# A change to a kernel

A Trainium2 kernel in Tile for eight cores. Each change is traced through the code before it is run; then its result is given, and at the end why.

## The inputs

From the reference program:

~~~python
kernel_name = 'mk_adaln_d1_jaxref_r8_c30d81'
~~~

The reference program's inputs, by name, type and shape, before any split over the cores:

~~~text
L0_attn_hidden_states: bfloat16 [16, 256, 256]
L0_attn_q_w: bfloat16 [2048, 256]
L0_attn_q_b: bfloat16 [2048]
L0_attn_k_w: bfloat16 [2048, 256]
L0_attn_k_b: bfloat16 [2048]
L0_attn_v_w: bfloat16 [2048, 256]
L0_attn_v_b: bfloat16 [2048]
L0_attn_a_w: bfloat16 [16, 256]
L0_attn_a_b: bfloat16 [16]
L0_attn_b_w: bfloat16 [16, 256]
L0_attn_b_b: bfloat16 [16]
L0_attn_og_w: bfloat16 [2048, 256]
L0_attn_o_w: bfloat16 [256, 2048]
L0_attn_o_b: bfloat16 [256]
L0_ffn_gate_w: bfloat16 [16, 256]
L0_ffn_w13: bfloat16 [16, 352, 256]
L0_ffn_w2: bfloat16 [16, 256, 176]
L0_ffn_sw13: bfloat16 [704, 256]
L0_ffn_sw2: bfloat16 [256, 352]
L0_c: bfloat16 [16, 256]
L0_wmod: bfloat16 [256, 1536]
~~~

## The kernel

This version passes the check below. Lines that stand in the diff are not repeated here, as marked.

~~~python
import math
import concourse.bass as bass
from concourse import mybir
F32 = mybir.dt.float32
BF = mybir.dt.bfloat16
AF = mybir.ActivationFunctionType
ALU = mybir.AluOpType
AX = mybir.AxisListType
C8 = ("core_a", "core_b", "hbm")
LN_EPS = 1e-5
NORM_FLOOR2 = (math.sqrt(128.0) * 1e-12) ** 2
PRE = 2.0 ** 16
TOPK_EPS = 1e-20
GROUPS = [list(range(8))]
def input_shard_spec():
    return {
        "L0_attn_hidden_states": (C8, None, None),
        "L0_attn_q_w": (C8, None),
        "L0_attn_k_w": (C8, None),
        "L0_attn_v_w": (C8, None),
        "L0_attn_og_w": (C8, None),
        "L0_attn_o_w": (None, C8),
        "L0_ffn_w13": (C8, None, None),
        "L0_ffn_w2": (C8, None, None),
        "L0_ffn_sw13": (C8, None),
        "L0_c": (C8, None),
    }
def kernel(tc, ins, outs):
    nc = tc.nc
    out = outs[0]
    x_d = ins["L0_attn_hidden_states"]
    PSUM = bass.MemoryType.PSUM
    from contextlib import ExitStack
    with ExitStack() as st:
        pool = lambda name, bufs=1, **kw: st.enter_context(tc.tile_pool(name=name, bufs=bufs, **kw))
        cst = pool("cst")
        wts = pool("wts")
        work = pool("work", 3)
        pp = pool("pp", 5, space=PSUM)
# ... lines 40 to 45 stand in the diff
        big = pool("big")
        KB = 1024
        stage_off = [48 * KB]
        def stage(shape, name):
            n = 2
            for d in shape[1:]:
                n *= d
            t = big.tile(shape, BF, name=name, offset=stage_off[0])
            stage_off[0] += -(-n // 32) * 32
            assert stage_off[0] <= 72 * KB
# ... lines 56 to 103 stand in the diff
                                pattern=[[1, 128]], channel_multiplier=-1)
        mask = cst.tile([128, 4, 128], BF, name="mask")
        nc.gpsimd.memset(mask[:], 1.0)
        nc.gpsimd.affine_select(out=mask[:], in_=mask[:], compare_op=ALU.is_ge, fill=0.0, base=0,
                                pattern=[[0, 4], [1, 128]], channel_multiplier=-1)
        nc.gpsimd.memset(mask[0:64, :, 64:128], 0.0)
        ones = cst.tile([128, 128], BF, name="ones")
        nc.gpsimd.memset(ones[:], 1.0)
        eps_t = cst.tile([128, 1], F32, name="eps_t")
        nc.gpsimd.memset(eps_t[:], LN_EPS)
        ln_pre = cst.tile([128, 1], F32, name="ln_pre")
        nc.gpsimd.memset(ln_pre[:], 0.5 * math.log(PRE))
        ev = {}
        for i, k in enumerate(("q", "k", "og", "v")):
            ev[k] = wts.tile([128, 2, 8, 256], BF, name="ev_" + k, offset=i * 8 * KB)
        ev["o"] = wts.tile([128, 8, 512], BF, name="ev_o", offset=32 * KB)
        ev["w13"] = wts.tile([128, 2, 8, 704], BF, name="ev_w13", offset=40 * KB)
# ... lines 121 to 141 stand in the diff
            if key in ("q", "k", "og", "v"):
                o = stage([128, 2, 256], "own_" + key)
                for a in range(2):
# ... lines 145 to 151 stand in the diff
                    for hp in range(2):
                        nc.tensor.transpose(ps[:, hp * 256 + a * 128:hp * 256 + a * 128 + 128],
                                            nat[key][:, a, hp * 128:hp * 128 + 128], ident[:])
                evac(o[:], ps[:, 0:512])
            own[key] = o
        def layer_norm_T(src, hT, sc1, sh, stats_tag):
            ps = tps("lnT")
            mv = work.tile([128, 4, 2], F32, name="mv", tag="mv")
            rs = work.tile([128, 4], F32, name="rs", tag="rs")
            xn = work.tile([128, 4, 256], BF, name="xn", tag="xn", bufs=1)
            for t in range(4):
# ... lines 163 to 170 stand in the diff
                for kh in range(2):
                    nc.tensor.transpose(ps[:, kh * 512 + t * 128:kh * 512 + t * 128 + 128],
                                        xn[:, t, kh * 128:kh * 128 + 128], ident[:])
            for b in range(2):
                for kh in range(2):
                    o = hT[:, kh, b * 256:b * 256 + 256]
                    i = ps[:, kh * 512 + b * 256:kh * 512 + b * 256 + 256]
                    if kh == 0:
                        nc.vector.tensor_scalar(out=o, in0=i, scalar1=sc1[:, kh, b:b + 1], scalar2=sh[:, kh, b:b + 1],
                                                op0=ALU.mult, op1=ALU.add)
                    else:
                        nc.scalar.activation(o, i, AF.Identity, scale=sc1[:, kh, b:b + 1], bias=sh[:, kh, b:b + 1])
        cT = cst.tile([128, 4, 2], BF, name="cT")
        modT = cst.tile([128, 8, 2], F32, name="modT")
        def mod_T(j0, dst0):
            ps = pp.tile([128, 512], F32, name="modps", tag="pp")
            for m in range(4):
                for i in range(4):
                    kh = i // 2
                    nc.tensor.matmul(ps[:, m * 2:m * 2 + 2], wmod[:, kh, j0 * 256 + m * 128:j0 * 256 + m * 128 + 128],
                                     cT[:, (i % 2) * 2 + kh, :], start=(i == 0), stop=(i == 3))
            nc.vector.tensor_copy(modT[:, dst0:dst0 + 2, :], ps[:, 0:4].rearrange("p (m b) -> p m b", b=2))
            nc.vector.tensor_scalar(out=modT[:, dst0 + 2:dst0 + 4, :], in0=ps[:, 4:8].rearrange("p (m b) -> p m b", b=2),
                                    scalar1=1.0, scalar2=None, op0=ALU.add)
        hT = cst.tile([128, 2, 512], BF, name="hT")
        with tc.collective(replica_groups=GROUPS, shared_outs=[ev[k][:] for k in ev], sems=8) as cc:
            sems = iter(cc.sems)
            def bcast(key, src, pat):
                s = next(sems)
                inc = cc.remote_dma_broadcast_einops(ev[key][:], src, remote_sem=s, repeat=pat)
                return s, inc, key
            PK = "R p k c -> S p k R c"
            PR = "R p c -> S p R c"
            pend = []
            tr_own("q")
            pend.append(bcast("q", own["q"][:], PK))
            ps = tps("smallT")
            for i in range(4):
                nc.tensor.transpose(ps[:, i * 2:i * 2 + 2], sc[:, i // 2, (i % 2) * 128:(i % 2) * 128 + 128], ident[0:2, 0:2])
            nc.vector.tensor_copy(cT[:].rearrange("p k b -> p (k b)"), ps[:, 0:8])
            mod_T(0, 0)
            layer_norm_T(x_sb, hT, modT[:, 2:4, :], modT[:, 0:2, :], "a")
            tr_own("k")
            pend.append(bcast("k", own["k"][:], PK))
            ps = tps("smallT2")
            nc.tensor.transpose(ps[:, 0:32], qkb[:], ident[0:32, 0:32])
            for kh in range(2):
                nc.tensor.transpose(ps[:, 32 + kh * 32:64 + kh * 32], bg[:, kh * 128:kh * 128 + 128], ident[0:32, 0:32])
            qkbT = cst.tile([128, 32], F32, name="qkbT")
            nc.vector.tensor_copy(qkbT[:], ps[:, 0:32])
            bgT = cst.tile([128, 2, 32], BF, name="bgT")
            nc.vector.tensor_copy(bgT[:].rearrange("p k c -> p (k c)"), ps[:, 32:96])
            tr_own("og")
# ... lines 224 to 275 stand in the diff
        def gate_mod():
            cB = cst.tile([128, 4, 2, 128], BF, name="cB")
            for b in range(2):
                nc.vector.tensor_copy(cB[:, :, b, :], cT[:, :, b:b + 1].to_broadcast([128, 4, 128]))
            for g, j in ((0, 2), (1, 5)):
                ps = pp.tile([128, 512], F32, name="gps", tag="pp")
                for b in range(2):
                    for i in range(4):
                        kh = i // 2
                        nc.tensor.matmul(ps[:, b * 256:b * 256 + 256], cB[:, (i % 2) * 2 + kh, b, :],
                                         wmod[:, kh, j * 256:j * 256 + 256], start=(i == 0), stop=(i == 3))
                sg = work.tile([128, 512], F32, name="sg", tag="sg", bufs=1)
                ab = work.tile([128, 512], F32, name="ab", tag="ab", bufs=1)
                nc.vector.tensor_scalar(out=sg[:], in0=ps[:], scalar1=0.0, scalar2=2.0, op0=ALU.is_ge, op1=ALU.mult)
                nc.scalar.activation(ab[:], ps[:], AF.Abs)
                nc.gpsimd.tensor_scalar(out=ab[:], in0=ab[:], scalar1=0.25, scalar2=None, op0=ALU.max)
# ... lines 292 to 358 stand in the diff
                psf = ps[:].rearrange("p h d -> p (h d)")
                nc.tensor.matmul(psf, ones[0:1, :], vb[:, hg * 512:hg * 512 + 512], start=True, stop=False)
                for kh in range(2):
                    nc.tensor.matmul(psf, hT[:, kh, t * 128:t * 128 + 128], wv[:, kh, hg * 512:hg * 512 + 512],
                                     start=False, stop=(kh == 1))
                nc.vector.tensor_tensor(out=gv[:, t, hg * 4:hg * 4 + 4, :], in0=ps[:],
                                        in1=sk[:, t, hg * 4:hg * 4 + 4].unsqueeze(2).to_broadcast([128, 4, 128]), op=ALU.mult)
            og = {}
            def do_s(h):
                ps = pp.tile([128, 512], F32, name="sT", tag="pp")
                for t in range(4):
                    sl = slice(t * 128, t * 128 + 128)
                    nc.tensor.matmul(ps[:, sl], kT[:, h, sl], qT[:, h, sl], start=True, stop=True)
                pT = big.tile([128, 512], BF, name="pT", tag="pT", bufs=3, offset=77 * KB)
                nc.vector.tensor_tensor(out=pT[:], in0=ps[:], in1=mask[:].rearrange("p t i -> p (t i)"), op=ALU.mult)
                return pT
            def do_av(h, pT):
                ps = pp.tile([128, 512], F32, name="oT", tag="pp")
                for t in range(4):
                    sl = slice(t * 128, t * 128 + 128)
                    nc.tensor.matmul(ps[:, sl], gv[:, t, h, :], pT[:, sl], start=True, stop=True)
                o = big.tile([128, 512], BF, name="og", tag="og", bufs=2, offset=80 * KB)
                nc.vector.tensor_tensor(out=o[:], in0=ps[:], in1=gT[:, h, :], op=ALU.mult)
                return o
            def do_oproj(h, o):
                for t in range(4):
                    nc.tensor.matmul(acc[t // 2][:, t % 2, :], o[:, t * 128:t * 128 + 128], wo[:, h, :],
                                     start=False, stop=(h == 15 and t % 2 == 1))
            for t in range(4):
                nc.tensor.matmul(acc[t // 2][:, t % 2, :], ones[0:1, :], ob[:], start=(t % 2 == 0), stop=False)
            for h in range(4):
                do_g(h)
            gate_mod()
            mod_T(3, 4)
            for t in range(4):
                do_v(t, 0)
            pend_pT = {}
            pend_o = {}
            for h in range(18):
                if h < 16:
                    if h + 4 < 16:
                        do_g(h + 4)
                        do_v(h % 4, h // 4 + 1)
                    pend_pT[h] = do_s(h)
                if 0 <= h - 1 < 16:
# ... lines 404 to 410 stand in the diff
                nc.vector.tensor_tensor(out=x1[:, 2 * b:2 * b + 2, :], in0=t1[:], in1=x_sb[:, 2 * b:2 * b + 2, :], op=ALU.add)
        if True:
            h2T = big.tile([128, 2, 512], BF, name="h2T", offset=64 * KB)
            layer_norm_T(x1, h2T, modT[:, 6:8, :], modT[:, 4:6, :], "b")
            psl = pmisc.tile([128, 4, 16], F32, name="psl", tag="misc")
            for t in range(4):
                for kh in range(2):
                    nc.tensor.matmul(psl[:, t, :], h2T[:, kh, t * 128:t * 128 + 128], bgT[:, kh, 16:32],
                                     start=(kh == 0), stop=(kh == 1))
            mx = cst.tile([128, 4], F32, name="mx")
# ... lines 421 to 428 stand in the diff
            em = cst.tile([128, 4, 16], F32, name="em")
            s6 = cst.tile([128, 4], F32, name="s6s")
            for t in range(4):
                nc.vector.max(out=t8[:, t, :], in_=e[:, t, :])
                nc.vector.scalar_tensor_tensor(out=em[:, t, :], in0=e[:, t, :], scalar=t8[:, t, 5:6], in1=e[:, t, :],
                                               op0=ALU.is_ge, op1=ALU.mult, accum_out=s6[:, t:t + 1])
            den = cst.tile([128, 4], F32, name="den")
            nc.vector.scalar_tensor_tensor(out=den[:], in0=z[:], scalar=TOPK_EPS, in1=s6[:], op0=ALU.mult, op1=ALU.add)
# ... lines 437 to 457 stand in the diff
                r, j = tiles[idx]
                n = 96 if j == 2 else 128
                if r == "s":
                    w, g0, u0 = s13T, j * 128, 352 + j * 128
                else:
                    w, g0, u0 = w13T, r * 704 + j * 128, r * 704 + 352 + j * 128
                pg = pp.tile([128, 512], F32, name="pg", tag="pp")
                pu = pp.tile([128, 512], F32, name="pu", tag="pp")
                for ps, c0 in ((pg, g0), (pu, u0)):
# ... lines 467 to 473 stand in the diff
                b = big.tile([128, 512], BF, name="b", tag="b", bufs=10, offset=70 * KB)
                nc.vector.tensor_tensor(out=b[0:n, :], in0=pu[0:n, :], in1=a[0:n, :], op=ALU.mult)
# ... lines 476 to 506 stand in the diff
~~~

## The check

Each version is built for the chip and then run in the instruction-level simulator with its race detector on. The run must end, and the outputs must be finite and agree with the reference within bounds. A version can fail by a data race, a semaphore race, a deadlock, NaN or inf, wrong values, a read of memory that it has not written, or a refusal by the build. The simulator fills memory that was never written with NaN and refuses most reads of bytes that still belong to an earlier tile. Tile gives a tile its slot at its first write; tiles of one tag take their slots in the order in which the code first writes them, while other ready work may be reordered; a deadlock over slots is found when the kernel is built. The race detector takes semaphore waits and drains, with what follows from them, as order. Queue order serves between TensorE's matmuls and transposes, except in the row-tile case below; on another engine it does not order a compute instruction's write after an earlier compute instruction's read, whatever the distance. It also counts as data races, when nothing orders them, two engines on one PSUM bank and 32-partition quadrant, reads included; two matmuls from different row tiles of one tiling mode into one bank and quadrant; and two Pool instructions in which different Q7 cores both read or both write the same 16 partitions, the cores being counted from each operand's start partition. A wait on an engine's compute instruction covers its earlier compute instructions. Most reads of SBUF or PSUM bytes last written under another tensor's name are refused, padding included.

## Change 1, to the kernel above

~~~diff
--- before.py
+++ after.py
@@ -40,6 +40,23 @@
         pacc = pool("pacc", 1, space=PSUM)
         pmisc = pool("pmisc", 1, space=PSUM)
         dr = pool("dr", 1, space=bass.MemoryType.DRAM)
+        def after(inst, dep, cls=mybir.DependencyClass.NoSync):
+            tc.add_manual_dep(inst.ins, dep.ins.name, mybir.DependencyInfo(cls, mybir.DependencyReason.DATA),
+                              reason="order")
+        tab = {"pre": None, "ops": []}
+        def table(name):
+            p = nc.scalar.preload_act_table_set(name)
+            for o in tab["ops"]:
+                after(p, o)
+            if tab["pre"] is not None:
+                after(p, tab["pre"])
+            tab["pre"], tab["ops"] = p, []
+        def act_t(*a, **k):
+            i = nc.scalar.activation(*a, **k)
+            after(i, tab["pre"])
+            tab["ops"].append(i)
+            return i
+        NLE, SILU = "natural_log_exp_and_others", "silu_and_others"
         x_sb = cst.tile([128, 4, 256], BF, name="x_sb")
         nc.sync.dma_start(out=x_sb[:], in_=x_d[:, :, :].rearrange("b (t p) f -> p (b t) f", p=128))
         nat = {}
@@ -56,48 +73,49 @@
             return t
         def load2(key, src, eng):
             t = stage([128, 2, 256], "nat_" + key)
-            eng.dma_start(out=t[:], in_=src[:, :].rearrange("(a p) f -> p a f", p=128))
             nat[key] = t
+            return eng.dma_start(out=t[:], in_=src[:, :].rearrange("(a p) f -> p a f", p=128))
         load2("q", ins["L0_attn_q_w"], nc.scalar)
         c_sb = cst.tile([2, 256], BF, name="c_sb")
         nc.sync.dma_start(out=c_sb[:], in_=ins["L0_c"][:, :])
         wmod = cst.tile([128, 2, 1536], BF, name="wmod")
         wmod_v = ins["L0_wmod"][:, :].rearrange("(k p) f -> p k f", p=128)
-        nc.sync.dma_start(out=wmod[:, :, 0:512], in_=wmod_v[:, :, 0:512])
+        nc.scalar.dma_start(out=wmod[:, :, 0:512], in_=wmod_v[:, :, 0:512])
         load2("k", ins["L0_attn_k_w"], nc.sync)
         qkb = cst.tile([32, 128], BF, name="qkb")
-        nc.sync.dma_start(out=qkb[0:16, :], in_=ins["L0_attn_q_b"][:].rearrange("(h d) -> h d", d=128))
-        nc.sync.dma_start(out=qkb[16:32, :], in_=ins["L0_attn_k_b"][:].rearrange("(h d) -> h d", d=128))
+        nc.gpsimd.dma_start(out=qkb[0:16, :], in_=ins["L0_attn_q_b"][:].rearrange("(h d) -> h d", d=128))
+        nc.gpsimd.dma_start(out=qkb[16:32, :], in_=ins["L0_attn_k_b"][:].rearrange("(h d) -> h d", d=128))
+        bg = cst.tile([32, 256], BF, name="bg")
+        nc.gpsimd.dma_start(out=bg[0:16, :], in_=ins["L0_attn_b_w"][:, :])
+        nc.gpsimd.dma_start(out=bg[16:32, :], in_=ins["L0_ffn_gate_w"][:, :])
+        bb = cst.tile([1, 16], BF, name="bb")
+        nc.gpsimd.dma_start(out=bb[:], in_=ins["L0_attn_b_b"][:].unsqueeze(0))
         load2("og", ins["L0_attn_og_w"], nc.sync)
         load2("v", ins["L0_attn_v_w"], nc.sync)
-        bg = cst.tile([32, 256], BF, name="bg")
-        nc.sync.dma_start(out=bg[0:16, :], in_=ins["L0_attn_b_w"][:, :])
-        nc.sync.dma_start(out=bg[16:32, :], in_=ins["L0_ffn_gate_w"][:, :])
+        late = []
+        late.append(load2("o", ins["L0_attn_o_w"], nc.sync))
         vb = cst.tile([1, 2048], BF, name="vb")
-        nc.sync.dma_start(out=vb[:], in_=ins["L0_attn_v_b"][:].unsqueeze(0))
+        late.append(nc.sync.dma_start(out=vb[:], in_=ins["L0_attn_v_b"][:].unsqueeze(0)))
         ob = cst.tile([1, 256], BF, name="ob")
-        nc.sync.dma_start(out=ob[:], in_=ins["L0_attn_o_b"][:].unsqueeze(0))
-        bb = cst.tile([1, 16], BF, name="bb")
-        nc.sync.dma_start(out=bb[:], in_=ins["L0_attn_b_b"][:].unsqueeze(0))
-        load2("o", ins["L0_attn_o_w"], nc.sync)
+        late.append(nc.sync.dma_start(out=ob[:], in_=ins["L0_attn_o_b"][:].unsqueeze(0)))
+        ns13 = stage([88, 256], "ns13")
+        late.append(nc.sync.dma_start(out=ns13[:], in_=ins["L0_ffn_sw13"][:, :]))
         n13 = stage([128, 6, 256], "n13")
         w13 = ins["L0_ffn_w13"]
-        nc.sync.dma_start(out=n13[:, 0:2, :], in_=w13[:, 0:128, :].rearrange("e p f -> p e f"))
-        nc.sync.dma_start(out=n13[:, 3:5, :], in_=w13[:, 176:304, :].rearrange("e p f -> p e f"))
+        late.append(nc.sync.dma_start(out=n13[:, 0:2, :], in_=w13[:, 0:128, :].rearrange("e p f -> p e f")))
+        late.append(nc.sync.dma_start(out=n13[:, 3:5, :], in_=w13[:, 176:304, :].rearrange("e p f -> p e f")))
         for e in range(2):
-            nc.sync.dma_start(out=n13[48 * e:48 * e + 48, 2, :], in_=w13[e, 128:176, :])
-            nc.sync.dma_start(out=n13[48 * e:48 * e + 48, 5, :], in_=w13[e, 304:352, :])
+            late.append(nc.sync.dma_start(out=n13[48 * e:48 * e + 48, 2, :], in_=w13[e, 128:176, :]))
+            late.append(nc.sync.dma_start(out=n13[48 * e:48 * e + 48, 5, :], in_=w13[e, 304:352, :]))
         n2 = stage([128, 2, 2, 128], "n2")
         n2t = stage([128, 2, 96], "n2t")
         for e in range(2):
             w2v = ins["L0_ffn_w2"][e].rearrange("(a p) i -> p a i", p=128)
-            nc.sync.dma_start(out=n2[:, :, e, :], in_=w2v[:, :, 0:128])
-            nc.sync.dma_start(out=n2t[:, :, 48 * e:48 * e + 48], in_=w2v[:, :, 128:176])
-        ns13 = stage([88, 256], "ns13")
-        nc.sync.dma_start(out=ns13[:], in_=ins["L0_ffn_sw13"][:, :])
+            late.append(nc.sync.dma_start(out=n2[:, :, e, :], in_=w2v[:, :, 0:128]))
+            late.append(nc.sync.dma_start(out=n2t[:, :, 48 * e:48 * e + 48], in_=w2v[:, :, 128:176]))
         ns2 = stage([128, 2, 352], "ns2")
-        nc.sync.dma_start(out=ns2[:], in_=ins["L0_ffn_sw2"][:, :].rearrange("(a p) i -> p a i", p=128))
-        nc.sync.dma_start(out=wmod[:, :, 512:1536], in_=wmod_v[:, :, 512:1536])
+        late.append(nc.sync.dma_start(out=ns2[:], in_=ins["L0_ffn_sw2"][:, :].rearrange("(a p) i -> p a i", p=128)))
+        late.append(nc.sync.dma_start(out=wmod[:, :, 512:1536], in_=wmod_v[:, :, 512:1536]))
         ident = cst.tile([128, 128], BF, name="ident")
         nc.gpsimd.memset(ident[:], 1.0)
         nc.gpsimd.affine_select(out=ident[:], in_=ident[:], compare_op=ALU.is_equal, fill=0.0, base=0,
@@ -121,21 +139,34 @@
         ev["w2"] = wts.tile([128, 8, 768], BF, name="ev_w2", offset=63 * KB)
         ev["s13"] = wts.tile([128, 2, 8, 88], BF, name="ev_s13", offset=75 * KB)
         sw2T = cst.tile([128, 3, 256], BF, name="sw2T")
+        wq = ev["q"][:].rearrange("p k r c -> p k (r c)")
+        wk = ev["k"][:].rearrange("p k r c -> p k (r c)")
+        wv = ev["v"][:].rearrange("p k r c -> p k (r c)")
+        wg = ev["og"][:].rearrange("p k r c -> p k (r c)")
+        wo = ev["o"][:].rearrange("p r (h o) -> p (r h) o", h=2)
+        w13T = ev["w13"][:].rearrange("p k r c -> p k (r c)")
+        w2T = ev["w2"][:].rearrange("p r (t o) -> p (r t) o", t=3)
+        s13T = ev["s13"][:].rearrange("p k r c -> p k (r c)")
         evac_i = [0]
         def evac(dst, src):
             evac_i[0] += 1
             if evac_i[0] % 2:
-                nc.vector.tensor_copy(dst, src)
-            else:
-                nc.scalar.copy(dst, src)
+                return nc.vector.tensor_copy(dst, src)
+            return nc.scalar.copy(dst, src)
         def tps(name="tp"):
             return pp.tile([128, 1024], BF, name=name, tag="pp")
+        warm = cst.tile([128, 512], BF, name="warm")
+        nc.vector.memset(warm[:], 0.0)
+        wps = pp.tile([128, 512], F32, name="wps", tag="pp")
+        for _ in range(6):
+            nc.tensor.matmul(wps[:], warm[:, 0:128], warm[:], start=True, stop=True)
         scf = cst.tile([2, 256], F32, name="scf")
-        nc.scalar.activation(scf[:], c_sb[:], AF.Silu)
+        table(SILU)
+        act_t(scf[:], c_sb[:], AF.Silu)
         sc = cst.tile([2, 2, 256], BF, name="sc")
         nc.vector.tensor_copy(sc[:, 0, :], scf[:])
         nc.vector.tensor_tensor(out=sc[:, 1, :], in0=scf[:], in1=sc[:, 0, :], op=ALU.subtract)
-        nc.scalar.preload_act_table_set("natural_log_exp_and_others")
+        table(NLE)
         own = {}
         def tr_own(key):
             ps = tps()
@@ -145,7 +176,10 @@
                     for kh in range(2):
                         nc.tensor.transpose(ps[:, kh * 256 + a * 128:kh * 256 + a * 128 + 128],
                                             nat[key][:, a, kh * 128:kh * 128 + 128], ident[:])
-                evac(o[:].rearrange("p k c -> p (k c)"), ps[:, 0:512])
+                ei = evac(o[:].rearrange("p k c -> p (k c)"), ps[:, 0:512])
+                if key == "q":
+                    for d in late:
+                        after(d, ei, mybir.DependencyClass.Sync)
             else:
                 o = stage([128, 512], "own_o")
                 for a in range(2):
@@ -163,8 +197,8 @@
                 s6 = work.tile([128, 6], F32, name="s6", tag="s6")
                 nc.vector.bn_stats(out=s6[:], in_=src[:, t, :])
                 nc.vector.bn_aggr(out=mv[:, t, :], in_=s6[:])
-            nc.scalar.activation(rs[:], mv[:, :, 1], AF.Ln, bias=eps_t[:])
-            nc.scalar.activation(rs[:], rs[:], AF.Exp, scale=-0.5)
+            act_t(rs[:], mv[:, :, 1], AF.Ln, bias=eps_t[:])
+            act_t(rs[:], rs[:], AF.Exp, scale=-0.5)
             for t in range(4):
                 nc.vector.tensor_scalar(out=xn[:, t, :], in0=src[:, t, :], scalar1=mv[:, t, 0:1],
                                         scalar2=rs[:, t:t + 1], op0=ALU.subtract, op1=ALU.mult)
@@ -224,52 +258,111 @@
             pend.append(bcast("og", own["og"][:], PK))
             tr_own("v")
             pend.append(bcast("v", own["v"][:], PK))
-            tr_own("o")
-            pend.append(bcast("o", own["o"][:], PR))
             o13 = stage([128, 2, 704], "o13")
-            for kh in range(2):
+            os13 = stage([128, 2, 88], "os13")
+            o2 = stage([128, 3, 256], "o2")
+            def late_o():
+                tr_own("o")
+                pend.append(bcast("o", own["o"][:], PR))
+            def late_s13():
                 ps = tps()
-                off = 0
-                for j in range(6):
-                    n = 96 if j % 3 == 2 else 128
-                    nc.tensor.transpose(ps[:, off:off + n], n13[0:n, j, kh * 128:kh * 128 + 128], ident[0:n, 0:n])
-                    off += n
-                evac(o13[:, kh, :], ps[:, 0:704])
-            os13 = stage([128, 2, 88], "os13")
-            ps = tps()
-            for kh in range(2):
-                nc.tensor.transpose(ps[:, kh * 88:kh * 88 + 88], ns13[:, kh * 128:kh * 128 + 128], ident[0:88, 0:88])
-            evac(os13[:].rearrange("p k c -> p (k c)"), ps[:, 0:176])
-            pend.append(bcast("s13", os13[:], PK))
-            pend.append(bcast("w13", o13[:], PK))
-            o2 = stage([128, 3, 256], "o2")
-            nc.gpsimd.memset(o2[96:128, 2, :], 0.0)
-            ps = tps()
-            for a in range(2):
-                for e in range(2):
-                    nc.tensor.transpose(ps[:, e * 256 + a * 128:e * 256 + a * 128 + 128], n2[:, a, e, :], ident[:])
-                nc.tensor.transpose(ps[0:96, 512 + a * 128:512 + a * 128 + 128], n2t[:, a, :], ident[:])
-            evac(o2[:, 0:2, :].rearrange("p t f -> p (t f)"), ps[:, 0:512])
-            evac(o2[0:96, 2, :], ps[0:96, 512:768])
-            pend.append(bcast("w2", o2[:].rearrange("p t f -> p (t f)"), PR))
-            ps = tps()
-            for j in range(3):
-                n = 96 if j == 2 else 128
+                for kh in range(2):
+                    nc.tensor.transpose(ps[:, kh * 88:kh * 88 + 88], ns13[:, kh * 128:kh * 128 + 128], ident[0:88, 0:88])
+                evac(os13[:].rearrange("p k c -> p (k c)"), ps[:, 0:176])
+                pend.append(bcast("s13", os13[:], PK))
+            def late_w13():
+                for kh in range(2):
+                    ps = tps()
+                    off = 0
+                    for j in range(6):
+                        n = 96 if j % 3 == 2 else 128
+                        nc.tensor.transpose(ps[:, off:off + n], n13[0:n, j, kh * 128:kh * 128 + 128], ident[0:n, 0:n])
+                        off += n
+                    evac(o13[:, kh, :], ps[:, 0:704])
+                pend.append(bcast("w13", o13[:], PK))
+            def late_w2():
+                nc.gpsimd.memset(o2[96:128, 2, :], 0.0)
+                ps = tps()
                 for a in range(2):
-                    nc.tensor.transpose(ps[0:n, j * 256 + a * 128:j * 256 + a * 128 + 128],
-                                        ns2[:, a, j * 128:j * 128 + n], ident[:])
-            evac(sw2T[:, 0:2, :].rearrange("p t f -> p (t f)"), ps[:, 0:512])
-            evac(sw2T[0:96, 2, :], ps[0:96, 512:768])
-            for s, inc, key in pend:
+                    for e in range(2):
+                        nc.tensor.transpose(ps[:, e * 256 + a * 128:e * 256 + a * 128 + 128], n2[:, a, e, :], ident[:])
+                    nc.tensor.transpose(ps[0:96, 512 + a * 128:512 + a * 128 + 128], n2t[:, a, :], ident[:])
+                evac(o2[:, 0:2, :].rearrange("p t f -> p (t f)"), ps[:, 0:512])
+                evac(o2[0:96, 2, :], ps[0:96, 512:768])
+                pend.append(bcast("w2", o2[:].rearrange("p t f -> p (t f)"), PR))
+            def late_sw2():
+                ps = tps()
+                for j in range(3):
+                    n = 96 if j == 2 else 128
+                    for a in range(2):
+                        nc.tensor.transpose(ps[0:n, j * 256 + a * 128:j * 256 + a * 128 + 128],
+                                            ns2[:, a, j * 128:j * 128 + n], ident[:])
+                evac(sw2T[:, 0:2, :].rearrange("p t f -> p (t f)"), ps[:, 0:512])
+                evac(sw2T[0:96, 2, :], ps[0:96, 512:768])
+            late_fns = {2: late_o, 5: late_s13, 7: late_w13, 10: late_w2, 12: late_sw2}
+            qT = big.tile([128, 16, 512], BF, name="qT", offset=0 * KB)
+            kT = big.tile([128, 16, 512], BF, name="kT", offset=16 * KB)
+            gT = big.tile([128, 16, 512], BF, name="gT", offset=32 * KB)
+            gv = big.tile([128, 4, 16, 128], BF, name="gv", offset=48 * KB)
+            nrm = pmisc.tile([128, 4, 32], F32, name="nrm", tag="misc")
+            psb = pp.tile([128, 4, 16], F32, name="psb", tag="pp")
+            for t in range(4):
+                for kh in range(2):
+                    nc.tensor.matmul(psb[:, t, :], hT[:, kh, t * 128:t * 128 + 128], bgT[:, kh, 0:16],
+                                     start=(kh == 0), stop=False)
+                nc.tensor.matmul(psb[:, t, :], ones[0:1, :], bb[:], start=False, stop=True)
+            beta = cst.tile([128, 4, 16], F32, name="beta")
+            bt = cst.tile([128, 4, 16], F32, name="bt")
+            nc.scalar.activation(bt[:], psb[:], AF.Abs)
+            act_t(bt[:], bt[:], AF.Exp, scale=-1.0)
+            act_t(bt[:], bt[:], AF.Ln, bias=1.0)
+            nc.vector.scalar_tensor_tensor(out=beta[:], in0=psb[:], scalar=0.0, in1=bt[:], op0=ALU.max, op1=ALU.add)
+            def proj(w, h):
+                ps = pp.tile([128, 512], F32, name="proj", tag="pp")
+                for kh in range(2):
+                    nc.tensor.matmul(ps[:], w[:, kh, h * 128:h * 128 + 128], hT[:, kh, :], start=(kh == 0), stop=(kh == 1))
+                return ps
+            for which, (w, dst) in enumerate(((wq, qT), (wk, kT))):
+                s_, inc_, key_ = pend[which]
+                cc.wait_inc(s_, inc_, acquire=[ev[key_][:]])
+                for h in range(16):
+                    if which == 0 and h in late_fns:
+                        late_fns[h]()
+                    ps = proj(w, h)
+                    col = which * 16 + h
+                    bias = qkbT[:, col:col + 1]
+                    if h % 3 == 2:
+                        nc.vector.tensor_scalar(out=dst[:, h, :], in0=ps[:], scalar1=bias, scalar2=None, op0=ALU.add)
+                    else:
+                        nc.scalar.activation(dst[:, h, :], ps[:], AF.Identity, bias=bias)
+                    sq = big.tile([128, 512], BF, name="sq", tag="sq", bufs=5, offset=72 * KB)
+                    eng = nc.gpsimd if h % 3 == 1 else nc.vector
+                    eng.tensor_tensor(out=sq[:], in0=dst[:, h, :], in1=dst[:, h, :], op=ALU.mult)
+                    for t in range(4):
+                        nc.tensor.matmul(nrm[:, t, col:col + 1], sq[:, t * 128:t * 128 + 128], ones[:, 0:1],
+                                         start=True, stop=True)
+            rqk = cst.tile([128, 4, 32], F32, name="rqk")
+            nc.vector.tensor_scalar(out=rqk[:], in0=nrm[:], scalar1=NORM_FLOOR2, scalar2=None, op0=ALU.max)
+            act_t(rqk[:], rqk[:], AF.Ln, scale=PRE)
+            act_t(rqk[:], rqk[:], AF.Exp, scale=-0.5, bias=ln_pre[:])
+            table(SILU)
+            sk = cst.tile([128, 4, 16], F32, name="sk")
+            nc.vector.tensor_tensor(out=sk[:], in0=rqk[:, :, 16:32], in1=beta[:], op=ALU.mult)
+            rq = cst.tile([128, 4, 16], BF, name="rq")
+            nc.vector.tensor_copy(rq[:], rqk[:, :, 0:16])
+            psr = tps("rqT")
+            for t in range(4):
+                nc.tensor.transpose(psr[0:16, t * 128:t * 128 + 128], rq[:, t, :], ident[:])
+            rqT = cst.tile([16, 512], BF, name="rqT")
+            nc.vector.tensor_copy(rqT[:], psr[0:16, 0:512])
+            rq_d = dr.tile([16, 512], BF, name="rq_d")
+            nc.sync.dma_start(out=rq_d[:], in_=rqT[:])
+            rqb = {}
+            def load_rqb(hh):
+                rqb[hh] = big.tile([128, 4, 512], BF, name="rqb", tag="rqb", bufs=2, offset=64 * KB)
+                nc.sync.dma_start(out=rqb[hh][:], in_=rq_d[hh * 4:hh * 4 + 4, :].partition_broadcast(128))
+            for s, inc, key in pend[2:]:
                 cc.wait_inc(s, inc, acquire=[ev[key][:]])
-        wq = ev["q"][:].rearrange("p k r c -> p k (r c)")
-        wk = ev["k"][:].rearrange("p k r c -> p k (r c)")
-        wv = ev["v"][:].rearrange("p k r c -> p k (r c)")
-        wg = ev["og"][:].rearrange("p k r c -> p k (r c)")
-        wo = ev["o"][:].rearrange("p r (h o) -> p (r h) o", h=2)
-        w13T = ev["w13"][:].rearrange("p k r c -> p k (r c)")
-        w2T = ev["w2"][:].rearrange("p r (t o) -> p (r t) o", t=3)
-        s13T = ev["s13"][:].rearrange("p k r c -> p k (r c)")
         acc = [pacc.tile([128, 2, 256], F32, name=f"acc{i}") for i in range(2)]
         x1 = cst.tile([128, 4, 256], F32, name="x1")
         gab = cst.tile([128, 2, 2, 256], F32, name="gab")
@@ -292,67 +385,11 @@
                 nc.vector.scalar_tensor_tensor(out=gab[:, g].rearrange("p b f -> p (b f)"), in0=sg[:], scalar=-1.0,
                                                in1=ab[:], op0=ALU.add, op1=ALU.mult)
         if True:
-            qT = big.tile([128, 16, 512], BF, name="qT", offset=0 * KB)
-            kT = big.tile([128, 16, 512], BF, name="kT", offset=16 * KB)
-            gT = big.tile([128, 16, 512], BF, name="gT", offset=32 * KB)
-            gv = big.tile([128, 4, 16, 128], BF, name="gv", offset=48 * KB)
-            nrm = pmisc.tile([128, 4, 32], F32, name="nrm", tag="misc")
-            psb = pp.tile([128, 4, 16], F32, name="psb", tag="pp")
-            for t in range(4):
-                for kh in range(2):
-                    nc.tensor.matmul(psb[:, t, :], hT[:, kh, t * 128:t * 128 + 128], bgT[:, kh, 0:16],
-                                     start=(kh == 0), stop=False)
-                nc.tensor.matmul(psb[:, t, :], ones[0:1, :], bb[:], start=False, stop=True)
-            beta = cst.tile([128, 4, 16], F32, name="beta")
-            bt = cst.tile([128, 4, 16], F32, name="bt")
-            nc.scalar.activation(bt[:], psb[:], AF.Abs)
-            nc.scalar.activation(bt[:], bt[:], AF.Exp, scale=-1.0)
-            nc.scalar.activation(bt[:], bt[:], AF.Ln, bias=1.0)
-            nc.vector.scalar_tensor_tensor(out=beta[:], in0=psb[:], scalar=0.0, in1=bt[:], op0=ALU.max, op1=ALU.add)
-            def proj(w, h):
-                ps = pp.tile([128, 512], F32, name="proj", tag="pp")
-                for kh in range(2):
-                    nc.tensor.matmul(ps[:], w[:, kh, h * 128:h * 128 + 128], hT[:, kh, :], start=(kh == 0), stop=(kh == 1))
-                return ps
-            for which, (w, dst) in enumerate(((wq, qT), (wk, kT))):
-                for h in range(16):
-                    ps = proj(w, h)
-                    col = which * 16 + h
-                    bias = qkbT[:, col:col + 1]
-                    if h % 3 == 2:
-                        nc.vector.tensor_scalar(out=dst[:, h, :], in0=ps[:], scalar1=bias, scalar2=None, op0=ALU.add)
-                    else:
-                        nc.scalar.activation(dst[:, h, :], ps[:], AF.Identity, bias=bias)
-                    sq = big.tile([128, 512], BF, name="sq", tag="sq", bufs=5, offset=72 * KB)
-                    eng = nc.gpsimd if h % 3 == 1 else nc.vector
-                    eng.tensor_tensor(out=sq[:], in0=dst[:, h, :], in1=dst[:, h, :], op=ALU.mult)
-                    for t in range(4):
-                        nc.tensor.matmul(nrm[:, t, col:col + 1], sq[:, t * 128:t * 128 + 128], ones[:, 0:1],
-                                         start=True, stop=True)
-            rqk = cst.tile([128, 4, 32], F32, name="rqk")
-            nc.vector.tensor_scalar(out=rqk[:], in0=nrm[:], scalar1=NORM_FLOOR2, scalar2=None, op0=ALU.max)
-            nc.scalar.activation(rqk[:], rqk[:], AF.Ln, scale=PRE)
-            nc.scalar.activation(rqk[:], rqk[:], AF.Exp, scale=-0.5, bias=ln_pre[:])
-            sk = cst.tile([128, 4, 16], F32, name="sk")
-            nc.vector.tensor_tensor(out=sk[:], in0=rqk[:, :, 16:32], in1=beta[:], op=ALU.mult)
-            rq = cst.tile([128, 4, 16], BF, name="rq")
-            nc.vector.tensor_copy(rq[:], rqk[:, :, 0:16])
-            psr = tps("rqT")
-            for t in range(4):
-                nc.tensor.transpose(psr[0:16, t * 128:t * 128 + 128], rq[:, t, :], ident[:])
-            rqT = cst.tile([16, 512], BF, name="rqT")
-            nc.vector.tensor_copy(rqT[:], psr[0:16, 0:512])
-            rq_d = dr.tile([16, 512], BF, name="rq_d")
-            nc.sync.dma_start(out=rq_d[:], in_=rqT[:])
-            rqb = {}
-            def load_rqb(hh):
-                rqb[hh] = big.tile([128, 4, 512], BF, name="rqb", tag="rqb", bufs=2, offset=64 * KB)
-                nc.sync.dma_start(out=rqb[hh][:], in_=rq_d[hh * 4:hh * 4 + 4, :].partition_broadcast(128))
             def do_g(h):
                 if h % 4 == 0:
                     load_rqb(h // 4)
                 ps = proj(wg, h)
-                nc.scalar.activation(gT[:, h, :], ps[:], AF.Silu)
+                act_t(gT[:, h, :], ps[:], AF.Silu)
                 nc.gpsimd.tensor_tensor(out=gT[:, h, :], in0=gT[:, h, :], in1=rqb[h // 4][:, h % 4, :], op=ALU.mult)
             def do_v(t, hg):
                 ps = pp.tile([128, 4, 128], F32, name="vps", tag="pp")
@@ -404,7 +441,7 @@
                     pend_o[h - 1] = do_av(h - 1, pend_pT.pop(h - 1))
                 if 0 <= h - 2 < 16:
                     do_oproj(h - 2, pend_o.pop(h - 2))
-            nc.scalar.preload_act_table_set("natural_log_exp_and_others")
+            table(NLE)
             for b in range(2):
                 t1 = work.tile([128, 2, 256], F32, name="t1", tag="t1", bufs=1)
                 nc.vector.tensor_tensor(out=t1[:], in0=acc[b][:], in1=gab[:, 0, b:b + 1, :].to_broadcast([128, 2, 256]), op=ALU.mult)
@@ -421,8 +458,8 @@
             nc.vector.tensor_reduce(out=mx[:], in_=psl[:], axis=AX.X, op=ALU.max)
             e = cst.tile([128, 4, 16], F32, name="e")
             nc.vector.tensor_tensor(out=e[:], in0=psl[:], in1=mx[:].unsqueeze(2).to_broadcast([128, 4, 16]), op=ALU.subtract)
-            nc.scalar.activation(e[:], e[:], AF.Exp)
-            nc.scalar.preload_act_table_set("silu_and_others")
+            act_t(e[:], e[:], AF.Exp)
+            table(SILU)
             z = cst.tile([128, 4], F32, name="z")
             nc.vector.tensor_reduce(out=z[:], in_=e[:], axis=AX.X, op=ALU.add)
             t8 = cst.tile([128, 4, 8], F32, name="t8")
@@ -437,21 +474,22 @@
             nc.vector.reciprocal(den[:], den[:])
             cmb = cst.tile([128, 4, 16], BF, name="cmb")
             nc.vector.tensor_tensor(out=cmb[:], in0=em[:], in1=den[:].unsqueeze(2).to_broadcast([128, 4, 16]), op=ALU.mult)
-            psc = tps("cmbT")
-            for t in range(4):
-                nc.tensor.transpose(psc[0:16, t * 128:t * 128 + 128], cmb[:, t, :], ident[:])
-            cmbT = cst.tile([16, 512], BF, name="cmbT")
-            nc.vector.tensor_copy(cmbT[:], psc[0:16, 0:512])
-            c_d = dr.tile([16, 512], BF, name="c_d")
-            nc.sync.dma_start(out=c_d[:], in_=cmbT[:])
             cbc = big.tile([128, 16, 512], BF, name="cbc", offset=32 * KB)
             ctl = big.tile([96, 8, 512], BF, name="ctl", offset=48 * KB)
-            cdv = c_d[:].rearrange("(r two) f -> two r f", two=2)
-            for q in range(4):
-                nc.sync.dma_start(out=cbc[:, q * 4:q * 4 + 4, :], in_=c_d[q * 4:q * 4 + 4, :].partition_broadcast(128))
-                for two in range(2):
-                    nc.sync.dma_start(out=ctl[48 * two:48 * two + 48, 2 * q:2 * q + 2, :],
-                                      in_=cdv[two, 2 * q:2 * q + 2, :].partition_broadcast(48))
+            def route():
+                psc = tps("cmbT")
+                for t in range(4):
+                    nc.tensor.transpose(psc[0:16, t * 128:t * 128 + 128], cmb[:, t, :], ident[:])
+                cmbT = cst.tile([16, 512], BF, name="cmbT")
+                nc.vector.tensor_copy(cmbT[:], psc[0:16, 0:512])
+                c_d = dr.tile([16, 512], BF, name="c_d")
+                nc.sync.dma_start(out=c_d[:], in_=cmbT[:])
+                cdv = c_d[:].rearrange("(r two) f -> two r f", two=2)
+                for q in range(4):
+                    nc.sync.dma_start(out=cbc[:, q * 4:q * 4 + 4, :], in_=c_d[q * 4:q * 4 + 4, :].partition_broadcast(128))
+                    for two in range(2):
+                        nc.sync.dma_start(out=ctl[48 * two:48 * two + 48, 2 * q:2 * q + 2, :],
+                                          in_=cdv[two, 2 * q:2 * q + 2, :].partition_broadcast(48))
             act = big.tile([128, 27, 512], BF, name="act", offset=0)
             tiles = [("s", j) for j in range(3)] + [(r, j) for r in range(8) for j in range(3)]
             def gu(idx):
@@ -467,7 +505,7 @@
                     for kh in range(2):
                         nc.tensor.matmul(ps[0:n, :], w[:, kh, c0:c0 + n], h2T[:, kh, :], start=(kh == 0), stop=(kh == 1))
                 a = big.tile([128, 512], BF, name="a", tag="a", bufs=4, offset=66 * KB)
-                nc.scalar.activation(a[0:n, :], pg[0:n, :], AF.Silu)
+                act_t(a[0:n, :], pg[0:n, :], AF.Silu)
                 if r == "s":
                     nc.vector.tensor_tensor(out=act[0:n, idx, :], in0=pu[0:n, :], in1=a[0:n, :], op=ALU.mult)
                     return
@@ -476,31 +514,26 @@
                 cc_ = ctl[0:n, r, :] if j == 2 else cbc[:, 2 * r + j, :]
                 eng = nc.gpsimd if j == 1 else nc.vector
                 eng.tensor_tensor(out=act[0:n, idx, :], in0=b[0:n, :], in1=cc_, op=ALU.mult)
-            def y_mm(idx, t):
-                r, j = tiles[idx]
-                n = 96 if j == 2 else 128
-                w = sw2T[0:n, j, :] if r == "s" else w2T[0:n, r * 3 + j, :]
-                nc.tensor.matmul(acc[t // 2][:, t % 2, :], act[0:n, idx, t * 128:t * 128 + 128], w,
-                                 start=(idx == 0 and t % 2 == 0), stop=(idx == 26 and t % 2 == 1))
-            LAG = 6
-            for idx in range(27):
+            for idx in range(3):
                 gu(idx)
-                if LAG <= idx:
-                    for t in range(4):
-                        y_mm(idx - LAG, t)
+            route()
+            for idx in range(3, 27):
+                gu(idx)
             gat = wts.tile([128, 4, 8, 256], BF, name="gat", offset=0)
             osb = cst.tile([128, 4, 256], BF, name="osb")
             outv = out[:, :, :].flatten_outer_dims().rearrange("(r t p) f -> t p r f", t=4, p=128)
             with tc.collective(replica_groups=GROUPS, shared_outs=[gat[:]], sems=4) as cc2:
-                for b in range(2):
-                    for idx in range(27 - LAG, 27):
-                        for t in (2 * b, 2 * b + 1):
-                            y_mm(idx, t)
-                    t2 = work.tile([128, 2, 256], F32, name="t2", tag="t2", bufs=1)
-                    nc.vector.tensor_tensor(out=t2[:], in0=acc[b][:], in1=gab[:, 1, b:b + 1, :].to_broadcast([128, 2, 256]), op=ALU.mult)
-                    for t in (2 * b, 2 * b + 1):
-                        nc.vector.tensor_tensor(out=osb[:, t, :], in0=t2[:, t % 2, :], in1=x1[:, t, :], op=ALU.add)
-                        cc2.remote_dma_broadcast_einops(gat[:, t], osb[:, t, :], remote_sem=cc2.sems[t], repeat="R p f -> S p R f")
+                for t in range(4):
+                    yp = pp.tile([128, 256], F32, name="yp", tag="pp")
+                    for idx in range(27):
+                        r, j = tiles[idx]
+                        n = 96 if j == 2 else 128
+                        w = sw2T[0:n, j, :] if r == "s" else w2T[0:n, r * 3 + j, :]
+                        nc.tensor.matmul(yp[:], act[0:n, idx, t * 128:t * 128 + 128], w, start=(idx == 0), stop=(idx == 26))
+                    t2 = work.tile([128, 256], F32, name="t2", tag="t2", bufs=2)
+                    nc.vector.tensor_tensor(out=t2[:], in0=yp[:], in1=gab[:, 1, t // 2, :], op=ALU.mult)
+                    nc.vector.tensor_tensor(out=osb[:, t, :], in0=t2[:], in1=x1[:, t, :], op=ALU.add)
+                    cc2.remote_dma_broadcast_einops(gat[:, t], osb[:, t, :], remote_sem=cc2.sems[t], repeat="R p f -> S p R f")
                 for t in range(4):
                     cc2.wait_inc(cc2.sems[t], 16, acquire=[gat[:, t]])
                     (nc.sync if t % 2 else nc.scalar).dma_start(out=outv[t], in_=gat[:, t])
~~~

### Trace

1. Hunks in order.
- Helpers `after`, `table` and `act_t` add order edges between ScalarE instructions.
- Loads are re-queued: `wmod` first third to scalar, `qkb`/`bg`/`bb` to gpsimd. The input loads from `o` on go into `late`.
- The weight views `wq`…`s13T` move up. `warm`/`wps` add six matmuls in tag `pp`.
- `tr_own("q")` gives every late load a Sync edge on its evacuation.
- `layer_norm_T` uses `act_t`.
- Weight preparation becomes `late_*` functions run inside the q projection, which moves into the collective with split `wait_inc` calls.
- `do_g` uses `act_t`, and table loads are explicit.
- `route()` is delayed behind `gu(2)`.
- `y_mm` with its lag is replaced by four `yp` accumulations in `pp`.

2. Late loads: can the forward edge close a cycle? `after(d, ei, Sync)` makes each late load wait for the first q evacuation. `evac_i` is 1 there, so `ei` is `nc.vector.tensor_copy`. It needs two-by-two transposes of `nat["q"]`, loaded by `load2("q", ..., nc.scalar)`, and `ident`, from Pool. Neither is late. The non-late SP loads (`x_sb`, `c_sb`, k, og, v) carry no such edge, and the late loads come behind them in the code. No path leads from a late load back to `ei`. `ei` is written inside the collective while the loads precede it; the printed lines show no barrier at its entry.

3. Who needs late bytes early? `mod_T(0, 0)` reads `wmod` columns 0 to 511 (m = 0 to 3, 128 each), which is the scalar-queue part. `qkb`, `bg` and `bb` are loaded on gpsimd without an edge. `vb` and `ob` are first read after the collective. `n13`, `n2`, `n2t`, `ns13` and `ns2` are read only in `late_*`. Each reader is a tracked reader of its tile, so it waits for its DMA.

4. Stage bytes. Five `nat` and five `own` tiles are 1024 each: 10240. Then n13 3072, n2 1024, n2t 384, ns13 512, ns2 1408, o13 2816, os13 352, o2 1536. The total is 21344 against 24576, so stage runs from 48 KB to under 69 KB. Now `qT` 0–16, `kT` 16–32 and `sq` 72–77 are live while stage is. None of them touches it. `gv` (48–64) and `rqb` (64–72) do overlap it, but their first writes are in `do_v` and `load_rqb`, written after the collective; `big.tile(...)` for `gv` takes no slot yet.

5. Semaphores. `pend` receives q, k, og, v before the loop. At which = 0: h = 2 appends o, h = 5 s13, h = 7 w13, h = 10 w2, and h = 12 sends nothing. That is eight sends for `sems=8`, each with its own semaphore. `wait_inc` takes `pend[0]`, `pend[1]`, then `pend[2:]`, six entries. Every send has one wait. Could a mid-collective wait starve a peer? The wait for q comes after all cores' sends of q, k, og and v in the code, and these sends need nothing from `ev`. The wait for k comes after the first projection, whose late sends need only local data. All eight cores run the same order, so no ring of waits forms.

6. `pp` slots, five banks; with `pacc` two and `pmisc` one, eight. At h = 2 the order is `tp` (late_o), then `proj`. The transposes need `nat_o`, which needs only `ei`; `proj` does not have to precede it. At h = 7 two tiles go first, at h = 10 one, at h = 12 one; each is freed by its evacuation. `psb` precedes the projections and is freed by `beta`, whose inputs are already complete. `wps` has no reader; it is freed after its matmuls, and the next writer is TensorE, where queue order serves.

7. PSUM accumulation. `nrm` has one start/stop matmul per column, so cleared bits elsewhere in the bank do not matter; the Trainium skill (PSUM) says `first_mm` clears bits and leaves data. `psb` closes each t before the next start. `yp` holds a single 27-step group: start at idx 0, stop at 26. Four t values use four of five slots.

8. ScalarE tables. Chain: SILU, `scf`, NLE, then layer norm a's Ln and Exp, `bt` Exp and Ln, `rqk` Ln and Exp, SILU, sixteen `do_g`, NLE, layer norm b and `e`, SILU, `gu`. Every edge points to an earlier instruction. Abs, Identity and copy stay outside the chain; the Trainium skill (ScalarE: Activation LUTs) places cheap fillers such as these in every set. The `gate_mod` Abs is therefore safe under either table.

9. Pool neighbours. `nc.gpsimd.memset(o2[96:128, 2, :], 0.0)` now sits between `sq` products for h = 7 and h = 10. Counted from partition 96, cores 0 and 1 write partitions that cores 6 and 7 write for `sq`. Do they meet? The bytes differ: `o2` lies below 69 KB, `sq` at 72 KB or above. Taken purely by partitions the rule could still bite. The kernel shown has the same memset with the full-width `ln_pre` memset ahead of it, and nothing printed there consumes `ln_pre` in between. That version passes, which does not exclude a bytes-blind reading. This stays the main doubt.

10. `sq` products: `dst[:, h, :]` is written by ScalarE for h % 3 of 0 or 1 and by VectorE for 2, then read by Pool or VectorE through tracked tiles; five `sq` slots are freed by the `nrm` matmuls. SBUF only on Pool, so it is legal.

11. Tail. `route()` writes `cbc` and `ctl` through `c_d` before `gu(3)`, the first reader; `gu(0..2)` return at `r == "s"`. `psc` is taken after `pg`/`pu` of idx 2, and `cmb` does not depend on them. `act` has 27 rows, 27 KB, and all are kept until the end. `yp[:]` is [128, 256], as is `gab[:, 1, t // 2, :]`; t = 0, 1 give batch 0 and 2, 3 batch 1, matching the old `b` split. For n = 96 both operands use 96 rows. `t2` with two slots is 2 KB, the same bytes as the old single one. `gat` still covers `ev` q and k, whose last reads are in the projections.

12. Values. The projection, beta and rqk formulas are unchanged, and the order of summing over idx is the same 0 to 26. No unwritten bytes are read: `sw2T[96:128, 2]` is skipped by n = 96, and `o2` rows 96–127 are zeroed before their send.

13. Weighing: no certain fault was found. The riskiest new access is `proj(wq, h)` reading `ev["q"]` while other broadcasts still run; `cc.wait_inc(s_, inc_, acquire=[ev[key_][:]])` closes it. The remaining risks are the Pool memset of step 9 as a data race and the forward Sync edges of step 2. The forecast is that the version should pass.

Verdict before the run: it passes the check (chance of passing: 66 in 100).

### Result

The version was refused by the build.

~~~text
ValueError: Not enough space for pool "big" with 82 kb per partition, max_allocated=0 in MemoryType.SB. There was 81.375 kb per partition left
Pool allocated at kernel.py:42
~~~

## Trying a fix

The build finds no room for pool "big": it needs 82 KB per partition and 81.375 KB is left. The 82 is fixed by `og`: offset 80 KB plus two slots of [128, 512] BF, 1 KB each. The shortage of 0.625 KB comes from the other SBUF pools. The change adds one tile there, `warm = cst.tile([128, 512], BF, name="warm")`, 1 KB; `t2` stays at 2 KB, and the other moved tiles keep their sizes. Before the change 82.375 KB was therefore left, and that line sets the fault off. A repair must give back at least 0.625 KB. Shrinking `warm` would shorten the six matmuls; placing it inside "big" at 80 KB keeps them whole, because `og` is first written long after they end and no `stage` or `sq` tile reaches there.

~~~diff
--- before.py
+++ after.py
@@ -156,5 +156,5 @@
         def tps(name="tp"):
             return pp.tile([128, 1024], BF, name=name, tag="pp")
-        warm = cst.tile([128, 512], BF, name="warm")
+        warm = big.tile([128, 512], BF, name="warm", offset=80 * KB)
         nc.vector.memset(warm[:], 0.0)
         wps = pp.tile([128, 512], F32, name="wps", tag="pp")
~~~

The "cst" pool returns to its old size, so 82.375 KB should be left for the 82 KB of "big", whose end does not move. `warm` covers 80 to 81 KB; the first `og` write waits for its last matmul, which needs only the memset, so no cycle arises. The refusal hid every later stage, so the forward Sync edges on `late`, the Pool memset beside `sq` and the mid-collective waits remain untested and hold the chance down. Chance of passing: 66 in 100.

The patched version passed the check.

The pass confirms that giving back the 1 KB of `warm` in `cst` cures the space fault; the patched version was not run on a chip. All six warm-up matmuls keep their width. The cost is that the first `og` write into 80 to 81 KB must follow the last use of `warm`. The `pT` bytes, 77 to 80 KB, were another place. The change's other hunks passed together, and none was tested alone.

## Why change 1 failed

The deciding rule comes from the build's message: `big` must get its whole extent per partition, here the 82 KB at which `og` ends, out of what the other SBUF pools leave. What protected the same pool in the passing kernel was a slack of 0.375 KB, less than the 1 KB that one [128, 512] bfloat16 tile takes in a neighbouring pool.

On a chip. The build refuses this version, so no program exists and nothing reaches a chip.

The trace in hindsight. No step asked where `warm` lives. Step 6 treated `wps` and its PSUM slot but passed over `warm = cst.tile([128, 512], BF, name="warm")`; step 4 added only the staging bytes inside `big`. SBUF was assumed to have room.

The printed code allowed the sum. Padded to 32 bytes, the printed tiles give `cst` 39360 bytes with `warm` and `cB`, `work` 10528, and `wts` 79616 (75 KB plus 2816). From the roughly 208 KiB that the Trainium skill's SBUF page calls usable, 83488 bytes remain, against 83968 needed. The build's own figure is 160 bytes lower still, which the printed tiles do not explain.

Step 5 treated `cc.wait_inc` as a wait in program order. By default it only declares a count and holds no engine; this core's later reads and writes of the `acquire=` buffers wait.

Step 9's doubt about `nc.gpsimd.memset(o2[96:128, 2, :], 0.0)` was no fault for the check: the patched version keeps that line and passed.

To carry over. When a change adds or enlarges a tile in any SBUF pool, add up all pools in bytes against the usable SBUF, even for one 1 KB tile.
